# A change to a kernel

A Trainium2 kernel in raw Bass. Each change is traced through the code before it is run; then its result is given, and at the end why.

## The inputs

From the reference program:

~~~python
kernel_name = 'mk_prb_d1_jaxref_r4_c3cc49'
_drawn_inputs = setup_inputs
def setup_inputs(seed: int=0):
    np.random.seed(seed)
    _w = jnp.asarray
    def _L0_attn_setup():
        import jax, jax.numpy as jnp
        import numpy as np
        N_HEAD = 16
        N_EMBED = 512
        N_BLOCK = 512
        THETA = 10000.0
        def _rope_cos_sin(n_head, head_dim):
            freqs = THETA ** (-(jnp.arange(0, head_dim, 2, dtype=jnp.float32) / head_dim))
            t = jnp.arange(n_head, dtype=jnp.float32)
            ang = jnp.outer(t, freqs)
            return (jnp.cos(ang)[None, :, None, :], jnp.sin(ang)[None, :, None, :])
        def _apply_rope(x, cos, sin):
            B, H, T, hd = x.shape
            xp = x.reshape(B, H, T, hd // 2, 2)
            a, b = (xp[..., 0], xp[..., 1])
            out = jnp.stack([a * cos - b * sin, a * sin + b * cos], axis=-1)
            return out.reshape(B, H, T, hd)
        key = jax.random.key(seed)
        ks = jax.random.split(key, 5)
        E = N_EMBED
        x = jax.random.normal(ks[0], (2, 512, E), dtype=jnp.float32)
        s = 1.0 / np.sqrt(E)
        w_attn = jax.random.normal(ks[1], (E, 3 * E), dtype=jnp.float32) * s
        b_attn = jnp.zeros((3 * E,), dtype=jnp.float32)
        w_proj = jax.random.normal(ks[2], (E, E), dtype=jnp.float32) * s
        b_proj = jnp.zeros((E,), dtype=jnp.float32)
        return {'x': x, 'w_attn': w_attn, 'b_attn': b_attn, 'w_proj': w_proj, 'b_proj': b_proj}
    _L0_attn_in = _L0_attn_setup()
    def _L0_ffn_setup():
        import jax, jax.numpy as jnp
        import numpy as np
        TOP_K = 2
        key = jax.random.key(seed)
        k1, k2, k3, k4 = jax.random.split(key, 4)
        B, S, H, I, E = (2, 256, 512, 352, 8)
        hidden_states = jax.random.normal(k1, (B, S, H), dtype=jnp.float32)
        gate_w = jax.random.normal(k2, (E, H), dtype=jnp.float32) * (1.0 / np.sqrt(H))
        w1 = jax.random.normal(k3, (E, 2 * I, H), dtype=jnp.float32) * (1.0 / np.sqrt(H))
        w2 = jax.random.normal(k4, (E, H, I), dtype=jnp.float32) * (1.0 / np.sqrt(I))
        return {'hidden_states': hidden_states, 'gate_w': gate_w, 'w1': w1, 'w2': w2}
    _L0_ffn_in = _L0_ffn_setup()
    _d = {'L0_attn_x': _L0_attn_in['x'], 'L0_attn_w_attn': _L0_attn_in['w_attn'], 'L0_attn_b_attn': _L0_attn_in['b_attn'], 'L0_attn_w_proj': _L0_attn_in['w_proj'], 'L0_attn_b_proj': _L0_attn_in['b_proj'], 'L0_ffn_gate_w': _L0_ffn_in['gate_w'], 'L0_ffn_w1': _L0_ffn_in['w1'], 'L0_ffn_w2': _L0_ffn_in['w2']}
    _x0 = _d['L0_attn_x']
    _d['L0_attn_x'] = jax.random.normal(jax.random.fold_in(jax.random.key(seed), 1), (2, 1024, 512), dtype=_x0.dtype)
    del _x0
    return _d
def setup_inputs(seed=0):
    import zlib
    import numpy as np
    out = dict(_drawn_inputs(seed))
    spreads = {'L0_attn_b_attn': (0.0, 0.8), 'L0_attn_b_proj': (0.0, 0.1)}
    factors = {}
    for name, (base, spread) in spreads.items():
        noise = np.random.default_rng([zlib.crc32(name.encode()), seed]).standard_normal(out[name].shape)
        drawn = base * np.exp(spread * noise) if base else spread * noise
        out[name] = jnp.asarray(drawn.astype(out[name].dtype))
    for name, factor in factors.items():
        out[name] = (out[name] * factor).astype(out[name].dtype)
    return out
~~~

## The kernel

This version passes the check below. Parts that the changes do not touch are left out, as marked.

~~~python
import concourse.bass as bass
from concourse import mybir
import itertools
from contextlib import ExitStack
F32 = mybir.dt.float32
F32R = mybir.dt.float32r
BF16 = mybir.dt.bfloat16
U32 = mybir.dt.uint32
I32 = mybir.dt.int32
ALU = mybir.AluOpType
ACT = mybir.ActivationFunctionType
AX = mybir.AxisListType
P = 128
B, S, D = 2, 1024, 512
T = B * S
H, HD = 16, 32
DK = D // P
CH = 512
# ... lines 19 to 21 left out
E, I, TOPK = 8, 352, 2
# ... lines 23 to 28 left out
SLOT_TILES = T * TOPK // P + E - 1
# ... lines 30 to 34 left out
EARLY = S // P
RING_E = 3
I_TILES = [(0, 128), (128, 128), (256, 96)]
def as_f32(ap):
    return ap.bitcast(F32)
# ... lines 40 to 42 left out
    def sbuf(self, name, shape, dtype):
        return self.ctx.enter_context(self.nc.sbuf_tensor(name, shape, dtype))
    def psum(self, name, shape, dtype=F32):
        return self.ctx.enter_context(self.nc.psum_tensor(name, shape, dtype))
    def sem(self, name):
        return self.ctx.enter_context(self.nc.semaphore(name))
def project_qkv(nc, keep, scratch, x, w_attn, bias_qk, bias_qk_pair, bias_v, gate_t, rope_cos, rope_sin,
                rope_cos_col, rope_sin_col):
    ctx = ExitStack()
    with ctx:
        m = Memory(nc, ctx)
        HALF = D // 2
        GATE = 2 * D + HALF
        WC = 3 * D + E
        w_lo = m.sbuf("w_lo", [P, DK, WC], F32R)
        w_hi = m.sbuf("w_hi", [P, DK, WC], F32R)
        w_raw = m.sbuf("w_raw", [P, DK, WC], F32)
        cos_row = m.sbuf("cos_row", [P, D], F32)
        sin_row = m.sbuf("sin_row", [P, D], F32)
        turned = [keep["o_t"][:, i, :].rearrange("p (k n) -> p k n", n=D) for i in range(2)]
        turned_cos = keep["w_proj"]
# ... lines 64 to 74 left out
        xt_hi = [m.sbuf(f"xt_hi{i}", [P, DK, CH], F32R) for i in range(2)]
        xt_lo = [m.sbuf(f"xt_lo{i}", [P, DK, CH], F32R) for i in range(2)]
# ... lines 77 to 79 left out
        st_v = keep["o_t"][:, 2:4, :].rearrange("p g t -> p (g t)")[:, 0:TPC * VW].rearrange(
            "p (i a h d) -> p i a h d", a=TPC, h=PAIR + 1, d=HD)
        rows = keep["x_rows"]
# ... lines 83 to 100 left out
        order = [("turn", 0, k) for k in range(DK)]
        for c in range(NCH):
            order += [("v", c, v) for v in range(2 * TPC)]
            for i in range(QK_TILES):
                order.append(("qk", c, i))
                if i == AHEAD_AT and c + 1 < NCH:
                    order += [("turn", c + 1, k) for k in range(DK)]
# ... lines 108 to 139 left out
        def _(sp):
# ... lines 141 to 144 left out
            for to, at in ((2 * D, 2 * D), (GATE + E, 2 * D + HALF)):
                sp.dma_start(w_raw[:, :, to:to + HALF], w_view[:, :, at:at + HALF]).then_inc(w_in[0], 16)
# ... lines 147 to 153 left out
            for c in range(NCH):
# ... lines 155 to 158 left out
                for i in range(QK_TILES):
                    j = c * QK_TILES + i
                    sp.wait_ge(st_ready, j + 1)
                    sp.dma_start(qk_hi_view[i, :, c * CH:(c + 1) * CH], as_f32(st_hi[:, j % STG, :])).then_inc(st_free[j % STG], 16)
                    sp.dma_start(qk_lo_view[i, :, c * CH:(c + 1) * CH], as_f32(st_lo[:, j % STG, :])).then_inc(st_free[j % STG], 16)
# ... lines 164 to 168 left out
        def _(pool):
# ... lines 170 to 181 left out
            for i, (lo, hi) in enumerate(parts[1:]):
                pair = w_raw[:, :, lo:hi].rearrange("p k (n two) -> p k n two", two=2)
                t = turned[i].rearrange("p k (n two) -> p k n two", two=2)
                pool.wait_ge(w_in[1 + i], 16)
                for k in range(DK):
# ... lines 187 to 189 left out
            for c in range(1, NCH):
                pool.wait_ge(rstd_done, min(c, 2) + 1)
                for a in range(TPC):
                    t = c * TPC + a
                    nc.gpsimd.tensor_scalar(rows[:, t, 0:D], rows[:, t, 0:D], mean_var[:, t, 0:1], rstd[:, t:t + 1],
                                            ALU.subtract, ALU.mult).then_inc(xn_done, 1)
        @block.scalar
        def _(act):
# ... lines 198 to 205 left out
            def take_root(lo, hi, chunks):
                act.wait_ge(stats_done, chunks)
                nc.scalar.activation(root[:, lo:hi], mean_var[:, lo:hi, 1], ACT.Sqrt, bias=eps[:]).then_inc(root_done, 1)
            def turned_high(c, k):
                act.wait_ge(turn_full, c * DK + k + 1)
                if c > 1:
                    act.wait_ge(qk_full, (c - 1) * QK_TILES)
                nc.scalar.copy(xt_hi[c % 2][:, k, :], bank_of("turn", c, k)[:]).then_inc(xt_hi_done, 1)
            def qk_high(i):
                lo, hi = parts[1 + i]
                for k in range(DK):
                    act.wait_ge(sum_done, i * DK + k + 1)
                    nc.scalar.copy(w_hi[:, k, lo:hi], w_raw[:, k, lo:hi]).then_inc(wqk_hi_done, 1)
# ... lines 219 to 225 left out
            for k in range(DK):
                nc.scalar.copy(w_hi[:, k, 2 * D:WC], w_raw[:, k, 2 * D:WC]).then_inc(wv_hi_done, 1)
# ... lines 228 to 231 left out
            for c in range(NCH):
                for i in range(QK_TILES):
# ... lines 234 to 253 left out
                    if i == AHEAD_AT and c + 1 < NCH:
                        for k in range(DK):
                            turned_high(c + 1, k)
        @block.vector
        def _(dve):
            V = nc.vector
            n = [0]
            def link(ins):
                n[0] += 1
                ins.then_inc(chain, 1)
                dve.wait_ge(chain, n[0])
            def invert(lo, hi, number):
                r, v, t = rstd[:, lo:hi], mean_var[:, lo:hi, 1], newton[:, lo:hi]
                dve.wait_ge(root_done, number)
                link(V.reciprocal(r, root[:, lo:hi]))
                link(V.tensor_tensor(t, r, r, ALU.mult))
                link(V.scalar_tensor_tensor(t, v, EPS, t, ALU.add, ALU.mult))
                link(V.tensor_scalar(t, t, -0.5, 1.5, ALU.mult, ALU.add))
                V.tensor_tensor(r, r, t, ALU.mult).then_inc(rstd_done, 1)
            def statistics(c):
# ... lines 274 to 279 left out
                link(last)
# ... lines 281 to 283 left out
            def turned_low(c, k):
                dve.wait_ge(xt_hi_done, c * DK + k + 1)
                V.tensor_tensor(xt_lo[c % 2][:, k, :], bank_of("turn", c, k)[:], as_f32(xt_hi[c % 2][:, k, :]),
                                ALU.subtract).then_inc(xt_done, 1)
            def qk_cos(i):
                lo, hi = parts[1 + i]
                dve.wait_ge(w_in[1 + i], 16)
                V.tensor_tensor(turned_cos[:], w_raw[:, :, lo:hi], cos_row[:].unsqueeze(1).to_broadcast([P, DK, D]),
                                ALU.mult).then_inc(cos_done, 1)
            def qk_sum(i, k):
                lo, hi = parts[1 + i]
                if k == 0:
                    dve.wait_ge(cos_done, i + 1)
                dve.wait_ge(turn_done, i * DK + k + 1)
                V.tensor_tensor(w_raw[:, k, lo:hi], turned_cos[:, k, :], turned[i][:, k, :], ALU.add).then_inc(sum_done, 1)
            def qk_low(i, k):
                lo, hi = parts[1 + i]
                dve.wait_ge(wqk_hi_done, i * DK + k + 1)
                V.tensor_tensor(w_lo[:, k, lo:hi], w_raw[:, k, lo:hi], as_f32(w_hi[:, k, lo:hi]), ALU.subtract).then_inc(wqk_done, 1)
            def qk_split(i):
                for k in range(DK + 2):
                    if k < DK:
# ... lines 306 to 308 left out
            def values(c, v):
# ... lines 310 to 312 left out
                pairs = slice(half * H // PAIR // 2, (half + 1) * H // PAIR // 2)
# ... lines 314 to 318 left out
                V.tensor_tensor(st_v[:, pairs, a, 0:PAIR + 1:PAIR, :], bank[:, 0:HALF].rearrange(by_pair, h=PAIR, d=HD),
                                bias_v_row[:, half * HALF:(half + 1) * HALF].rearrange(by_pair, h=PAIR, d=HD),
                                ALU.add).then_inc(v_ready, 1)
# ... lines 322 to 326 left out
            def shift_logits(c):
                dve.wait_ge(v_ready, (c + 1) * 2 * TPC)
                link_in_chunk(c, 0, V.tensor_reduce(top1[:], logits[:], AX.X, ALU.max))
                V.tensor_tensor(shifted[:], logits[:], per_token(top1[:]), ALU.subtract).then_inc(shift_ready, 1)
            def choose(c):
                number = iter(range(1, CHOICE_LINKS))
                dve.wait_ge(expd_done, c + 1)
                link_in_chunk(c, next(number), V.tensor_reduce(denom[:, 0, :], expd[:], AX.X, ALU.add))
# ... lines 335 to 349 left out
                tiles = slice(c * TPC, (c + 1) * TPC)
                V.tensor_tensor(keep["both"][:, tiles, :], mask[:, 0], mask[:, 1], ALU.add)
                for j in range(TOPK):
                    V.tensor_copy(keep["mask"][:, j, tiles, :], mask[:, j])
                link_in_chunk(c, next(number), V.tensor_tensor(pair_sum[:, 0, :], best[:, :, 0], best[:, :, 1], ALU.add))
                link_in_chunk(c, next(number), V.reciprocal(pair_sum[:, 1, :], pair_sum[:, 0, :]))
                for j in range(TOPK):
                    last = V.tensor_tensor(keep["weight"][:, j, tiles], best[:, :, j], pair_sum[:, 1, :], ALU.mult)
# ... lines 358 to 366 left out
            for a in range(TPC // 2, TPC):
                V.tensor_scalar(rows[:, a, 0:D], rows[:, a, 0:D], mean_var[:, a, 0:1], rstd[:, a:a + 1],
                                ALU.subtract, ALU.mult).then_inc(xn_done, 1)
# ... lines 370 to 373 left out
            link(V.tensor_tensor(bias_rot, bias_col, cos_col, ALU.mult))
            V.tensor_tensor(bias_rot, bias_rot, bias_tmp, ALU.add).then_inc(bias_done, 2)
            for k in range(DK):
                dve.wait_ge(wv_hi_done, k + 1)
                V.tensor_tensor(w_lo[:, k, 2 * D:WC], w_raw[:, k, 2 * D:WC], as_f32(w_hi[:, k, 2 * D:WC]),
                                ALU.subtract).then_inc(wv_done, 1)
                turned_low(0, k)
            qk_cos(0)
            for c in range(NCH):
# ... lines 383 to 391 left out
                for i in range(QK_TILES):
# ... lines 393 to 396 left out
                    V.scalar_tensor_tensor(st_lo[:, j % STG, :], bank_of("qk", c, i)[:], bias_rot[:, i:i + 1],
                                           as_f32(st_hi[:, j % STG, :]), ALU.add, ALU.subtract).then_inc(st_ready, 1)
# ... lines 399 to 408 left out
                    if i == AHEAD_AT and c + 1 < NCH:
                        for k in range(DK):
                            turned_low(c + 1, k)
        @block.tensor
        def _(pe):
            def claim(*use):
                at = number_of[use]
                if at < RING:
                    return
                kind, c, i = order[at - RING]
                if kind == "turn":
                    pe.wait_ge(xt_done, c * DK + i + 1)
# ... lines 421 to 424 left out
            def turn(c):
                pe.wait_ge(xn_done, (c + 1) * TPC)
                for k in range(DK):
# ... lines 428 to 431 left out
            def value_terms(c, v, k):
                a, half = V_HALVES[v]
                cols = slice(GATE + E, WC) if half else slice(2 * D, GATE + E)
                out = bank_of("v", c, v)[:, 0:cols.stop - cols.start]
                hi, lo = xt_hi[c % 2][:, k, a * P:(a + 1) * P], xt_lo[c % 2][:, k, a * P:(a + 1) * P]
                nc.tensor.matmul(out, hi, w_hi[:, k, cols], start=(k == 0), stop=False)
                nc.tensor.matmul(out, hi, w_lo[:, k, cols], start=False, stop=False)
                return nc.tensor.matmul(out, lo, w_hi[:, k, cols], start=False, stop=(k == DK - 1))
            def values(c, group):
                for k in range(DK):
                    if c == 0:
                        pe.wait_ge(wv_done, k + 1)
                    pe.wait_ge(xt_done, c * DK + k + 1)
                    for v in group:
# ... lines 446 to 448 left out
                        if k == DK - 1:
                            last.then_inc(v_full, 1)
            def queries_keys(c, i):
                claim("qk", c, i)
                out = bank_of("qk", c, i)[:]
                cols = slice(i * P, (i + 1) * P)
                for k in range(DK):
                    if c == 0 and i % NG == 0:
                        pe.wait_ge(wqk_done, i // NG * DK + k + 1)
                    nc.tensor.matmul(out, w_hi[:, k, cols], xt_hi[c % 2][:, k, :], start=(k == 0), stop=False)
                    nc.tensor.matmul(out, w_hi[:, k, cols], xt_lo[c % 2][:, k, :], start=False, stop=False)
                    last = nc.tensor.matmul(out, w_lo[:, k, cols], xt_hi[c % 2][:, k, :], start=False, stop=(k == DK - 1))
# ... lines 461 to 474 left out
def route(nc, m, keep, count_banks):
    rank_ps, total_ps = count_banks
    iota_rows = m.sbuf("iota_rows", [P, NT], F32)
    iota_tile = m.sbuf("iota_tile", [1, SLOT_TILES], F32)
    before = m.sbuf("before", [P, P], BF16)
    ones = m.sbuf("ones16", [P, P], BF16)
    mask, both = keep["mask"], keep["both"]
    prefix = [m.sbuf(f"prefix{i}", [P, NT // 2 + NT, E], F32) for i in range(2)]
    over = m.sbuf("over", [P, E, NT], F32)
    tiles = m.sbuf("tiles", [P, E], F32)
# ... lines 485 to 489 left out
    passed = m.sbuf("passed", [1, SLOT_TILES, E], F32)
    owner = m.sbuf("owner", [1, 2, SLOT_TILES], F32)
    ends = m.sbuf("ends", [1, E], F32)
    slot_of = m.sbuf("slot_of", [1, SLOT_TILES], F32)
# ... lines 494 to 497 left out
    def pool_part(pool):
        nc.gpsimd.iota(iota_rows[:], pattern=[[P, NT]], base=0, channel_multiplier=0,
                       allow_small_or_imprecise_dtypes=True).then_inc(consts, 1)
        nc.gpsimd.iota(iota_tile[:], pattern=[[1, SLOT_TILES]], base=0, channel_multiplier=0,
# ... lines 502 to 504 left out
        nc.gpsimd.memset(before[:], 0.0).then_inc(pool_chain, 1)
        pool.wait_ge(pool_chain, 1)
        nc.gpsimd.affine_select(out=before[:], in_=before[:], compare_op=ALU.is_ge, fill=1.0, base=0,
                                pattern=[[-1, P]], channel_multiplier=1).then_inc(consts, 1)
    def pe_part(pe):
        pe.wait_ge(consts, 4)
        rows = both[:].rearrange("p a e -> p (a e)")
        nc.tensor.matmul(rank_ps[:, 0:NT * E], before[:], rows, start=True, stop=True).then_inc(counted, 1)
        nc.tensor.matmul(total_ps[:, 0:NT * E], ones[:], rows, start=True, stop=True).then_inc(counted, 1)
    def dve_part(dve):
        n = [0]
        def link(ins):
            n[0] += 1
            ins.then_inc(chain, 1)
            dve.wait_ge(chain, n[0])
        V = nc.vector
        for b in prefix:
            link(V.memset(b[:, 0:NT // 2, :], 0.0))
        dve.wait_ge(consts, 4)
        dve.wait_ge(counted, 2)
        link(V.tensor_copy(prefix[0][:, NT // 2:, :], total_ps[:, 0:NT * E].rearrange("p (a e) -> p a e", e=E)))
        at, step = 0, 1
        while step < NT:
            now, then = prefix[1 - at], prefix[at]
            link(V.tensor_tensor(now[:, NT // 2:, :], then[:, NT // 2:, :], then[:, NT // 2 - step:NT // 2 - step + NT, :], ALU.add))
            at, step = 1 - at, 2 * step
        upto_tile = prefix[at][:, NT // 2:, :]
        before_tile = prefix[at][:, NT // 2 - 1:NT // 2 - 1 + NT, :]
# ... lines 533 to 538 stand in the diff
        link(V.tensor_tensor(base[:], upto[:], tiles[:], ALU.subtract))
        link(V.scalar_tensor_tensor(place[:], base[:].unsqueeze(1).to_broadcast([P, NT, E]), float(P),
                                    before_tile, ALU.mult, ALU.add))
        link(V.tensor_tensor(place[:], rank_ps[:, 0:NT * E].rearrange("p (a e) -> p a e", e=E), place[:], ALU.add))
        for j in range(TOPK):
            last = V.tensor_tensor(picked[:, j], mask[:, j], place[:], ALU.mult)
        link(last)
        link(V.tensor_reduce(slot_f[:].rearrange("p j a -> p (j a)"), picked[:].rearrange("p j a e -> p (j a) e"), AX.X, ALU.add))
        V.tensor_copy(keep["slot"][:], slot_f[:]).then_inc(slots_done, 1)
    def dve_owners(dve):
        V = nc.vector
        n = [0]
        def link(ins):
            n[0] += 1
            ins.then_inc(owner_chain, 1)
            dve.wait_ge(owner_chain, n[0])
        link(V.tensor_tensor(passed[:], upto[0:1, :].unsqueeze(1).to_broadcast([1, SLOT_TILES, E]),
                             iota_tile[:].unsqueeze(2).to_broadcast([1, SLOT_TILES, E]), ALU.is_le))
        link(V.tensor_reduce(owner[:, 0, :], passed[:], AX.X, ALU.add))
        link(V.tensor_scalar(owner[:, 1, :], owner[:, 0, :], float(E - 1), None, ALU.min))
        V.tensor_copy(keep["tile_expert"][:], owner[:, 1, :])
        link(V.tensor_scalar(owner[:, 0, :], owner[:, 1, :], float(RING_E), -float(RING_E), ALU.is_ge, ALU.mult))
        link(V.tensor_tensor(slot_of[:], owner[:, 1, :], owner[:, 0, :], ALU.add))
        link(V.tensor_scalar(owner[:, 0, :], owner[:, 1, :], float(2 * RING_E), -float(RING_E), ALU.is_ge, ALU.mult))
        link(V.tensor_tensor(slot_of[:], slot_of[:], owner[:, 0, :], ALU.add))
        V.tensor_copy(keep["tile_slot"][:], slot_of[:])
        link(V.tensor_scalar(ends[:], upto[0:1, :], 1.0, None, ALU.add))
        V.tensor_copy(keep["expert_end"][:], ends[:]).then_inc(owners_done, 1)
    return pool_part, pe_part, dve_part, dve_owners, slots_done, owners_done
def experts(nc, keep, scratch, x, b_proj, w1_t, w2_t, out):
    ctx = ExitStack()
    with ctx:
        m = Memory(nc, ctx)
        o_t, tile_expert = keep["o_t"], keep["tile_expert"]
        w1 = m.sbuf("w1", [P, RING_E, DK, 2 * I], F32)
        w2 = m.sbuf("w2", [P, RING_E, len(I_TILES), D], F32)
        wp = keep["w_proj"]
        ident = m.sbuf("ident3", [P, P], F32)
# ... lines 577 to 583 stand in the diff
        y = m.sbuf("y", [P, 2, D], F32)
        tag = m.sbuf("tag", [P, 2, XW - D], F32)
        warm = m.sbuf("warm", [P, 1], F32)
        carrier = m.sbuf("carrier_y", [P, 2], F32)
        gu = [[m.psum(f"gu{r}{j}", [P, CH]) for j in range(2)] for r in range(2)]
        turn_ps, hid_ps = m.psum("turn_ps", [P, CH]), m.psum("hid_ps", [P, CH])
        down = [m.psum(f"down{r}", [P, CH]) for r in range(2)]
        ident_done, pool_chain = m.sem("ident3_done"), m.sem("pool_chain3")
        weights_in = [m.sem(f"weights_in{e}") for e in range(E)]
        expert_ready = m.sem("expert_ready")
        proj_full, res_done = m.sem("proj_full"), m.sem("res_done")
        rows_in = [m.sem(f"rows_in{r}") for r in range(2)]
        tag_in = [m.sem(f"tag_in{r}") for r in range(2)]
        acc_started = keep["acc_started"]
# ... lines 598 to 603 stand in the diff
        in_rows = scratch["routed"].rearrange("(a p) d -> a p d", p=P)
        acc_rows = scratch["acc"][0:T, :].rearrange("(a p) (g t) -> a p g t", p=P, t=P)
        block = ctx.enter_context(nc.Block())
        def run_tiles(engine, tile, tail=1):
            for i in range(4):
                tile(i, i % 2, i // 2)
            with engine.Fori(2, (SLOT_TILES - tail) // 2) as pairs:
                tile(pairs * 2, 0, pairs)
# ... lines 612 to 617 stand in the diff
            return isinstance(i, int) and i < 2
        @block.sync
        def _(sp):
            def load_weights(e):
                at = e % RING_E
                sp.dma_start(w1[:, at], w1_t[e].rearrange("(k p) n -> p k n", p=P)).then_inc(weights_in[e], 16)
                sp.dma_start(w2[:, at, 0:2, :], w2_t[e, 0:2 * P, :].rearrange("(k p) n -> p k n", p=P)).then_inc(weights_in[e], 16)
                sp.dma_start(w2[0:I - 2 * P, at, 2, :], w2_t[e, 2 * P:I, :]).then_inc(weights_in[e], 16)
            def announce(e):
                sp.wait_ge(weights_in[e], 3 * 16)
                sp.sem_inc(expert_ready, 1)
            for e in range(RING_E):
# ... lines 630 to 637 stand in the diff
                load_weights(e)
                announce(e)
            sp.wait_ge(added, 16 * SLOT_TILES)
            for b in range(B):
                sp.dma_start(out[b], scratch["acc"][b * S:(b + 1) * S, :]).then_inc(stored, 16)
            sp.wait_ge(stored, 16 * B)
        @block.gpsimd
        def _(pool):
            nc.gpsimd.memset(ident[:], 0.0).then_inc(pool_chain, 1)
            pool.wait_ge(pool_chain, 1)
            nc.gpsimd.affine_select(out=ident[:], in_=ident[:], compare_op=ALU.not_equal, fill=1.0, base=0,
                                    pattern=[[-1, P]], channel_multiplier=1).then_inc(ident_done, 1)
            def load_tag(i, r):
                pool.dma_start(tag[:, r:r + 1, :], in_rows[bass.ds(i, 1), :, D:XW].rearrange("a p d -> p a d")).then_inc(tag_in[r], 16)
            def tile(i, r, half):
                pool.wait_ge(y_read, i + 2)
                if past(i, 1):
                    pool.wait_ge(added, i * 16)
                if past(i, 2):
                    pool.wait_ge(carried, i - 1)
                nc.gpsimd.tensor_tensor(carrier[:, r:r + 1], ident[:, 0:1], ident[:, 0:1], ALU.mult).then_inc(carried, 1)
                pool.indirect_dma_start(out=scratch["acc"], out_offset=bass.IndirectOffsetOnAxis(
                    ap=tag[:, r, 0:1].bitcast(U32), axis=0), in_=y[:, r, :], in_offset=None, compute_op=ALU.add).then_inc(added, 16)
                if not (isinstance(i, int) and i == SLOT_TILES - 1):
                    load_tag(i + 1, 1 - r)
            load_tag(0, 0)
            pool.wait_ge(acc_started, 16 * NT)
            run_tiles(pool, tile)
            pool.wait_ge(added, 16 * SLOT_TILES)
        @block.scalar
        def _(act):
            def load_rows(i, r):
                act.dma_start(rows[:, r:r + 1, :], in_rows[bass.ds(i, 1), :, 0:D].rearrange("a p d -> p a d")).then_inc(rows_in[r], 16)
            def rows_to_sbuf(i, r):
# ... lines 672 to 678 stand in the diff
                if not early(i):
                    act.wait_ge(added, i * 16 - 16)
                nc.scalar.activation(y[:, r, :], down[r][:], ACT.Copy, scale=tag[:, r, 1:2]).then_inc(y_read, 1)
# ... lines 682 to 693 stand in the diff
            load_rows(0, 0)
            load_rows(1, 1)
            act.wait_ge(ident_done, 1)
# ... lines 697 to 702 stand in the diff
                act.wait_ge(res_done, a + 1)
                act.dma_start(acc_rows[at], o_t[:, :, at * P:(at + 1) * P]).then_inc(acc_started, 16)
            run_tiles(act, tile, 3)
            y_to_sbuf(SLOT_TILES - 2, 1, (SLOT_TILES - 2) // 2)
# ... lines 707 to 731 stand in the diff
        def _(pe):
            def turn_rows(i, r, half):
                pe.wait_ge(rows_in[r], (half + 1) * 16)
                if not (isinstance(i, int) and i == 0):
                    pe.wait_ge(turned_read, i)
# ... lines 737 to 747 stand in the diff
                if not (isinstance(i, int) and i == 0):
                    pe.wait_ge(hid_read, i)
                for k, (at, n) in enumerate(I_TILES):
                    last = nc.tensor.transpose(hid_ps[0:n, k * P:(k + 1) * P], hidden[r][:, at:at + n], ident[:])
                last.then_inc(hid_turned, 1)
            def down_product(i, r, e):
                pe.wait_ge(hid_read, i + 1)
                if not early(i):
                    pe.wait_ge(y_read, i)
                for k, (at, n) in enumerate(I_TILES):
                    last = nc.tensor.matmul(down[r][:], hidden_t[r][0:n, k, :],
# ... lines 759 to 791 stand in the diff
                    last = nc.tensor.matmul(gu[a % 2][a // 2 % 2][:], o_t[:, g, at * P:(at + 1) * P], wp[:, g, :],
# ... lines 793 to 801 stand in the diff
    ROUNDS = NG * SETS
    TQ = S // P
    NC = S // CH
    STACK = 3 * HD + 2
    HIGH_STEP = 8
    FIRST_LOAD = 4
    SENT_PER_ROUND = 5
    BIAS_ROUND = 10
    LEAD = 36
    TURN_LAG = 2
    LOW_LAG = 1
    steps = [(c, j) for c in range(NC) for j in range((c + 1) * TPC)]
    NS = len(steps)
    diagonals = [k for k, (c, j) in enumerate(steps) if j >= c * TPC]
# ... lines 816 to 827 left out
    def unit_at(slot):
        n, u = divmod(slot + LEAD, NU)
        return (n, u) if n < ROUNDS else None
    def turn_at(slot):
        n, rest = divmod(slot - TURN_SLOT, NU)
        return n if rest == 0 and 0 <= n < ROUNDS else None
    places = []
    for slot in range(-LEAD, SLOTS):
        if turn_at(slot) is not None:
            places.append(("turn", turn_at(slot), 0))
        if unit_at(slot) is not None:
            places.append(("unit", *unit_at(slot)))
    place_of = {what: at for at, what in enumerate(places)}
    ctx = ExitStack()
    with ctx:
# ... lines 843 to 860 left out
        o_t = keep["o_t"]
        res = keep["x_rows"][:, :, 0:D]
# ... lines 863 to 887 left out
        proj_full, res_done = m.sem("proj_early_full"), m.sem("res_early_done")
# ... lines 889 to 895 left out
        route_pool, route_pe, route_dve, route_owners, slots_done, owners_done = route(nc, m, keep, scores_t[0:2])
# ... lines 897 to 904 left out
        def last_stage_uses(span):
            last = PAIRS * (span + 1) * NC
            return [(slot, (last - 1 - slot) // STAGES + 1) for slot in range(STAGES)]
        def set_heads(n):
            i, g = set_of(n)
            first = g * HG + i % PAIRS * PAIR
            return i, i // PAIRS, slice(first, first + PAIR)
        def load_part(queue, n, part, number):
            i, b, heads = set_heads(n)
            stack, r, (hi0, hi1, lo) = ((q_st[i], 0, (0, 2, 1)), (k_st[i], 1, (0, 1, 2)))[part]
            at, name = ((hi0, "qk_hi"), (lo, "qk_lo"), (hi1, "qk_hi"))[number]
            queue.dma_start(as_f32(stack[at * HD:(at + 1) * HD, :, :]),
# ... lines 917 to 922 left out
        def _(sp):
            def rows(n):
                i, _ = set_of(n)
                sp.wait_ge(row_lo_done, n + 1)
                for at, row in ((3 * HD, row_hi), (3 * HD + 1, row_lo)):
                    sp.dma_start(as_f32(q_st[i][at:at + 1, :, :].rearrange("o h (i t) -> o (h i) t", t=P)),
                                 as_f32(row[:])).then_inc(row_in, 16)
            def sort_out(n, c):
                i, g = set_of(n)
                b, pair = i // PAIRS, i % PAIRS
                slot, _ = stage_of(n, c)
                sp.wait_ge(staged, n * NC + c + 1)
                for h in range(PAIR):
                    head = pair * PAIR + h
                    sp.dma_start(scratch["totals"][span_of(n), head:head + 1, c * CH:(c + 1) * CH],
                                 stage[slot][(h + 1) * HD:(h + 1) * HD + 1, :]).then_inc(stage_out[slot], 16)
                for h in range(PAIR):
                    head = pair * PAIR + h
                    sp.dma_start(o_t[head * HD:(head + 1) * HD, g, b * S + c * CH:b * S + (c + 1) * CH],
                                 stage[slot][3 * h * HD:(3 * h + 1) * HD, :]).then_inc(stage_out[slot], 16)
            def load_totals(span):
                for slot, uses in last_stage_uses(span):
                    sp.wait_ge(stage_out[slot], 16 * OUTS * uses)
# ... lines 946 to 978 left out
            for a in range(EARLY):
                sp.wait_ge(res_done, a + 1)
                sp.dma_start(acc_rows[a], o_t[:, :, a * P:(a + 1) * P]).then_inc(keep["acc_started"], 16)
        @block.gpsimd
        def _(pool):
            route_pool(pool)
            nc.gpsimd.iota(keep["x_rows"][:, :, D].bitcast(U32), pattern=[[P, NT]], base=0, channel_multiplier=1).then_inc(numbered, 1)
# ... lines 986 to 998 left out
            for i in range(SETS):
                nc.gpsimd.memset(as_f32(k_st[i][3 * HD:STACK, :, :]), -1.0).then_inc(minus_ones, 1)
            def scatter(number):
                j, a = divmod(number, NT)
                if a == 0:
                    if j:
                        pool.wait_ge(scattered, 16 * j * NT)
                    nc.gpsimd.tensor_copy(keep["x_rows"][:, :, D + 1], keep["weight"][:, j, :]).then_inc(weighted, 1)
                    pool.wait_ge(weighted, j + 1)
                pool.indirect_dma_start(out=scratch["routed"], out_offset=bass.IndirectOffsetOnAxis(
                    ap=keep["slot"][:, j, a:a + 1], axis=0), in_=keep["x_rows"][:, a, :], in_offset=None).then_inc(scattered, 16)
            def add_bias(a):
# ... lines 1011 to 1014 left out
                nc.gpsimd.tensor_tensor(res[:, a, :], res[:, a, :], bp[:], ALU.add).then_inc(biased, 1)
            sent = iter(range(TOPK * NT))
            pool.wait_ge(slots_done, 1)
            def scale_span(span):
                g, b = span // B, span % B
                part = o_t[:, g, b * S:(b + 1) * S]
                pool.wait_ge(share_rows_in, 16 * HG * (span + 1))
                for slot, uses in last_stage_uses(span):
                    pool.wait_ge(stage_out[slot], 16 * OUTS * uses)
                nc.gpsimd.tensor_tensor(part, part, share_rows[:], ALU.mult).then_inc(scaled, 1)
            for n in range(ROUNDS):
                for k in range(NS):
# ... lines 1027 to 1039 left out
                    if k == TPC and BIAS_ROUND <= n < BIAS_ROUND + EARLY // 2:
                        add_bias(2 * (n - BIAS_ROUND))
                        add_bias(2 * (n - BIAS_ROUND) + 1)
            for a in range(EARLY, NT):
# ... lines 1044 to 1049 left out
        def _(act):
            def row_high(n):
# ... lines 1052 to 1054 left out
                nc.scalar.copy(row_hi[:], mb[place_of["turn", n, 0] % RING][0:PAIR * TQ, 0:P]).then_inc(row_hi_done, 1)
            def stage_bank(n, c):
                slot, uses = stage_of(n, c)
                act.wait_ge(pv_done, n * NS + (c + 1) * (c + 2) // 2 * TPC)
                if uses:
                    act.wait_ge(stage_out[slot], 16 * OUTS * uses)
                nc.scalar.copy(stage[slot][:], o_acc[c][:]).then_inc(staged, 1)
# ... lines 1062 to 1073 left out
            for n in range(ROUNDS):
                if n == SETS:
                    act.dma_start(keep["w_proj"][:], w_proj.rearrange("(g p) d -> p g d", p=P)).then_inc(w_proj_in, 16)
                for k, (c, j) in enumerate(steps):
# ... lines 1078 to 1087 left out
                    if k < FIRST_LOAD and 0 <= (n - BIAS_ROUND + 1) * FIRST_LOAD + k < NT:
# ... lines 1089 to 1091 left out
                        act.dma_start(res[:, a, :], x[a // TQ, a % TQ * P:(a % TQ + 1) * P, :]).then_inc(res_in[a // 2], 16)
# ... lines 1093 to 1103 left out
        def _(dve):
            def unit(n, u):
# ... lines 1106 to 1111 left out
                if t // TPC == c:
                    nc.vector.tensor_tensor_reduce(out=masked_scores[bank][:, 0:w], in0=scores, in1=mask_m[:, CH - w:CH],
                                                   scale=1.0, scalar=NEG, op0=ALU.add, op1=ALU.max,
# ... lines 1115 to 1121 left out
            def row_low(n):
                dve.wait_ge(row_hi_done, n + 1)
                nc.vector.tensor_tensor(row_lo[:], mb[place_of["turn", n, 0] % RING][0:PAIR * TQ, 0:P], as_f32(row_hi[:]),
                                        ALU.subtract).then_inc(row_lo_done, 1)
# ... lines 1126 to 1130 left out
            def ahead(slot):
                if unit_at(slot) is not None:
                    n, u = unit_at(slot)
# ... lines 1134 to 1136 left out
                if turn_at(slot - LOW_LAG) is not None:
                    row_low(turn_at(slot - LOW_LAG))
            route_dve(dve)
            dve.wait_ge(consts, 4)
            for slot in range(-LEAD, 0):
                ahead(slot)
# ... lines 1143 to 1149 left out
            for a in range(EARLY):
                dve.wait_ge(proj_full, a + 1)
                dve.wait_ge(biased, a + 1)
                nc.vector.tensor_tensor(o_t[:, :, a * P:(a + 1) * P], proj_banks[a % len(proj_banks)][:].rearrange("p (g t) -> p g t", t=P),
                                        res[:, a, :].rearrange("p (g t) -> p g t", t=P), ALU.add).then_inc(res_done, 1)
# ... lines 1155 to 1157 left out
        def _(pe):
            def claim(at):
                if at < RING:
                    return
                what, n, u = places[at - RING]
# ... lines 1163 to 1166 left out
            def unit(n, u):
# ... lines 1168 to 1170 left out
                at = place_of["unit", n, u]
                if u == 0:
                    pe.wait_ge(qk_in[i], (g + 1) * 16 * QK_LOADS)
                claim(at)
                nc.tensor.matmul(mb[at % RING][:, 0:w], q_st[i][0:3 * HD, h, t * P:(t + 1) * P],
                                 k_st[i][0:3 * HD, h, c * CH:c * CH + w], start=True, stop=True).then_inc(m_full, 1)
            def turn(n):
                at = place_of["turn", n, 0]
                pe.wait_ge(mx_done, n + 1)
                claim(at)
                nc.tensor.transpose(mb[at % RING][0:PAIR * TQ, 0:P], mx[n % 2][:].rearrange("p h i -> p (h i)"), ident[:]).then_inc(turned, 1)
# ... lines 1182 to 1214 left out
            def ahead(slot):
                if turn_at(slot) is not None:
                    turn(turn_at(slot))
                if unit_at(slot) is not None:
                    unit(*unit_at(slot))
            route_pe(pe)
            pe.wait_ge(consts, 4)
            for slot in range(-LEAD, 0):
                ahead(slot)
# ... lines 1224 to 1244 left out
            for a in range(EARLY):
                if a >= len(proj_banks):
                    pe.wait_ge(res_done, a - len(proj_banks) + 1)
                for g in range(NG):
                    last = nc.tensor.matmul(proj_banks[a % len(proj_banks)][:], o_t[:, g, a * P:(a + 1) * P], keep["w_proj"][:, g, :],
                                            start=(g == 0), stop=(g == NG - 1))
                last.then_inc(proj_full, 1)
def attention_and_experts(nc, x, w_attn, bias_qk, bias_qk_pair, bias_v, w_proj, b_proj, gate_t, w1_t, w2_t,
                          rope_cos, rope_sin, rope_cos_col, rope_sin_col, out):
    scratch = {
        "qk_hi": nc.dram_tensor("qk_hi", [2 * D, T], F32).ap(),
        "qk_lo": nc.dram_tensor("qk_lo", [2 * D, T], F32).ap(),
# ... lines 1257 to 1263 left out
    with ctx:
        m = Memory(nc, ctx)
        keep = {
            "o_t": m.sbuf("o_t", [P, NG, T], F32),
            "w_proj": m.sbuf("w_proj", [P, NG, D], F32),
            "slot": m.sbuf("slot", [P, TOPK, NT], U32),
            "weight": m.sbuf("weight", [P, TOPK, NT], F32),
            "tile_expert": m.sbuf("tile_expert", [1, SLOT_TILES], I32),
            "x_rows": m.sbuf("x_rows", [P, NT, XW], F32),
            "expert_end": m.sbuf("expert_end", [1, E], I32),
            "tile_slot": m.sbuf("tile_slot", [1, SLOT_TILES], I32),
            "acc_started": m.sem("acc_started"),
        }
        with ExitStack() as until_attended:
            m = Memory(nc, until_attended)
            keep["mask"] = m.sbuf("mask", [P, TOPK, NT, E], F32)
            keep["both"] = m.sbuf("both", [P, NT, E], BF16)
            project_qkv(nc, keep, scratch, x, w_attn, bias_qk, bias_qk_pair, bias_v, gate_t, rope_cos, rope_sin,
# ... lines 1282 to 1315 left out
~~~

## The check

Each version is built for the chip and then run in the instruction-level simulator with its race detector on. The run must end, and the outputs must be finite and agree with the reference within bounds. A version can fail by a data race, a semaphore race, a deadlock, NaN or inf, wrong values, a read of memory that it has not written, or a refusal by the build. The simulator fills memory that was never written with NaN and refuses most reads of bytes that still belong to an earlier tile. The race detector takes semaphore waits and drains, with what follows from them, as order. Queue order serves between TensorE's matmuls and transposes, except in the row-tile case below; on another engine it does not order a compute instruction's write after an earlier compute instruction's read, whatever the distance. It also counts as data races, when nothing orders them, two engines on one PSUM bank and 32-partition quadrant, reads included; two matmuls from different row tiles of one tiling mode into one bank and quadrant; and two Pool instructions in which different Q7 cores both read or both write the same 16 partitions, the cores being counted from each operand's start partition. A wait on an engine's compute instruction covers its earlier compute instructions. Most reads of SBUF or PSUM bytes last written under another tensor's name are refused, padding included.

## Change 1, to the kernel above

~~~diff
--- before.py
+++ after.py
@@ -533,6 +533,7 @@
         link(V.tensor_tensor(over[:], upto_tile[:, NT - 1, :].unsqueeze(2).to_broadcast([P, E, NT]),
                              iota_rows[:].unsqueeze(1).to_broadcast([P, E, NT]), ALU.is_gt))
         link(V.tensor_reduce(tiles[:], over[:], AX.X, ALU.add))
+        link(V.tensor_scalar(tiles[:], tiles[:], 1.0, None, ALU.max))
         link(V.tensor_copy(upto[:, 0:1], tiles[:, 0:1]))
         for e in range(1, E):
             link(V.tensor_tensor(upto[:, e:e + 1], upto[:, e - 1:e], tiles[:, e:e + 1], ALU.add))
@@ -577,7 +578,10 @@
         LATE = NT - EARLY
         res = keep["x_rows"][:, :, 0:D]
         rows = m.sbuf("rows", [P, 2, D], F32)
-        rows_t = [m.sbuf(f"rows_t{r}", [P, D], F32) for r in range(2)]
+        rows_hi = [m.sbuf(f"rows_hi{r}", [P, D], F32R) for r in range(2)]
+        rows_lo = [m.sbuf(f"rows_lo{r}", [P, D], F32R) for r in range(2)]
+        w1_hi = [m.sbuf(f"w1_hi{r}", [P, DK, 2 * I], F32R) for r in range(2)]
+        w1_lo = [m.sbuf(f"w1_lo{r}", [P, DK, 2 * I], F32R) for r in range(2)]
         gated = m.sbuf("gated", [P, I], F32)
         hidden = [m.sbuf(f"hidden{r}", [P, I], F32) for r in range(2)]
         hidden_t = [m.sbuf(f"hidden_t{r}", [P, len(I_TILES), P], F32) for r in range(2)]
@@ -598,6 +602,8 @@
         added, stored = m.sem("added"), m.sem("stored")
         carried, warmed = m.sem("carried"), m.sem("silu_table_warmed")
         turned, turned_read = m.sem("rows_turned"), m.sem("rows_t_done")
+        rows_hi_done, w1_hi_done, w1_done = m.sem("rows_hi_done"), m.sem("w1_hi_done"), m.sem("w1_done")
+        tile_ready = m.sem("tile_ready")
         gu_full, silu_done, hidden_done = m.sem("gu_full"), m.sem("silu_done"), m.sem("hidden_done")
         hid_turned, hid_read = m.sem("hid_turned"), m.sem("hid_t_done")
         y_full, y_read = m.sem("y_full"), m.sem("y_read")
@@ -612,6 +618,12 @@
                 tile(pairs * 2 + 1, 1, pairs)
             for i in range(SLOT_TILES - tail, SLOT_TILES):
                 tile(i, i % 2, i // 2)
+        def expert_at(engine, i):
+            return engine.value_load(tile_expert[0:1, bass.ds(i, 1)], min_val=0, max_val=E - 1)
+        def slot_at(engine, i):
+            return engine.value_load(keep["tile_slot"][0:1, bass.ds(i, 1)], min_val=0, max_val=RING_E - 1)
+        def w1_rows(slot, k):
+            return w1[:, bass.ds(slot, 1), k, :].rearrange("p o n -> p (o n)")
         def past(i, least):
             return not isinstance(i, int) or i >= least
         def early(i):
@@ -630,8 +642,9 @@
                 if e:
                     sp.wait_ge(res_done, 3 * e)
                 load_weights(e)
-            for e in range(RING_E):
-                announce(e)
+                if e:
+                    announce(e - 1)
+            announce(RING_E - 1)
             for e in range(RING_E, E):
                 end = sp.value_load(keep["expert_end"][0:1, e - RING_E:e - RING_E + 1], min_val=1, max_val=SLOT_TILES + 1)
                 sp.wait_ge(y_read, end)
@@ -672,7 +685,15 @@
                 act.wait_ge(turned, i + 1)
                 if not early(i):
                     act.wait_ge(gu_full, 2 * (i - 1))
-                nc.scalar.copy(rows_t[r][:], turn_ps[:]).then_inc(turned_read, 1)
+                nc.scalar.copy(rows_hi[r][:], turn_ps[:]).then_inc(rows_hi_done, 1)
+            def up_weights_high(r, slot, ks):
+                for k in ks:
+                    nc.scalar.copy(w1_hi[r][:, k, :], w1_rows(slot, k)).then_inc(w1_hi_done, 1)
+            def await_up_weights(i):
+                if past(i, 2):
+                    act.wait_ge(gu_full, (i - 1) * 2)
+                act.wait_ge(tile_ready, i + 1)
+                return slot_at(act, i)
             def y_to_sbuf(i, r, half):
                 act.wait_ge(y_full, i + 1)
                 act.wait_ge(tag_in[r], half * 16 + 16)
@@ -682,12 +703,17 @@
             def tile(i, r, half):
                 if past(i, 2):
                     y_to_sbuf(i - 2, r, half - 1)
+                more = not (isinstance(i, int) and i == SLOT_TILES - 1)
+                if more:
+                    slot = await_up_weights(i + 1)
+                    up_weights_high(1 - r, slot, range(0, DK // 2))
                 act.wait_ge(gu_full, i * 2 + 1)
                 if past(i, 1):
                     act.wait_ge(hidden_done, i)
                 nc.scalar.activation(gated[:], gu[r][0][:, 0:I], ACT.Silu).then_inc(silu_done, 1)
-                if not (isinstance(i, int) and i == SLOT_TILES - 1):
+                if more:
                     rows_to_sbuf(i + 1, 1 - r)
+                    up_weights_high(1 - r, slot, range(DK // 2, DK))
                 if not (isinstance(i, int) and i + 3 >= SLOT_TILES):
                     load_rows(i + 3, 1 - r)
             act.sem_inc(y_read, 1)
@@ -697,6 +723,7 @@
             nc.scalar.activation(warm[:], ident[:, 0:1], ACT.Silu).then_inc(warmed, 1)
             for a in range(LATE):
                 if a == LATE - 1:
+                    up_weights_high(0, await_up_weights(0), range(DK))
                     rows_to_sbuf(0, 0)
                     load_rows(2, 0)
                 at = EARLY + a
@@ -707,25 +734,46 @@
             y_to_sbuf(SLOT_TILES - 1, 0, (SLOT_TILES - 1) // 2)
         @block.vector
         def _(dve):
-            for a in range(LATE):
-                at = EARLY + a
-                dve.wait_ge(proj_full, a + 1)
-                nc.vector.tensor_tensor(o_t[:, :, at * P:(at + 1) * P], gu[a % 2][a // 2 % 2][:].rearrange("p (g t) -> p g t", t=P),
-                                        res[:, at, :].rearrange("p (g t) -> p g t", t=P), ALU.add).then_inc(res_done, 1)
             def hidden_to_sbuf(i, r):
                 dve.wait_ge(hid_turned, i + 1)
                 if not early(i):
                     dve.wait_ge(y_full, i - 1)
                 nc.vector.tensor_copy(hidden_t[r][:, 0:2, :], hid_ps[:, 0:2 * P].rearrange("p (k t) -> p k t", t=P))
                 nc.vector.tensor_copy(hidden_t[r][0:I - 2 * P, 2, :], hid_ps[0:I - 2 * P, 2 * P:3 * P]).then_inc(hid_read, 1)
+            def rows_low(i, r):
+                dve.wait_ge(rows_hi_done, i + 1)
+                if not early(i):
+                    dve.wait_ge(gu_full, 2 * (i - 1))
+                nc.vector.tensor_tensor(rows_lo[r][:], turn_ps[:], as_f32(rows_hi[r][:]), ALU.subtract).then_inc(turned_read, 1)
+            def up_weights_low(i, r, slot, ks):
+                if past(i, 2):
+                    dve.wait_ge(gu_full, (i - 1) * 2)
+                for k in ks:
+                    dve.wait_ge(w1_hi_done, i * DK + (k + 1))
+                    nc.vector.tensor_tensor(w1_lo[r][:, k, :], w1_rows(slot, k), as_f32(w1_hi[r][:, k, :]), ALU.subtract).then_inc(w1_done, 1)
             def tile(i, r, half):
+                more = not (isinstance(i, int) and i == SLOT_TILES - 1)
+                if more:
+                    slot = slot_at(dve, i + 1)
+                    up_weights_low(i + 1, 1 - r, slot, range(0, DK // 2))
                 if not (isinstance(i, int) and i == 0):
                     hidden_to_sbuf(i - 1, 1 - r)
+                if more:
+                    rows_low(i + 1, 1 - r)
+                    up_weights_low(i + 1, 1 - r, slot, range(DK // 2, DK))
                 dve.wait_ge(silu_done, i + 1)
                 dve.wait_ge(gu_full, i * 2 + 2)
                 if not early(i):
                     dve.wait_ge(hid_turned, i - 1)
                 nc.vector.tensor_tensor(hidden[r][:], gu[r][1][:, 0:I], gated[:], ALU.mult).then_inc(hidden_done, 1)
+            for a in range(LATE):
+                at = EARLY + a
+                dve.wait_ge(proj_full, a + 1)
+                nc.vector.tensor_tensor(o_t[:, :, at * P:(at + 1) * P], gu[a % 2][a // 2 % 2][:].rearrange("p (g t) -> p g t", t=P),
+                                        res[:, at, :].rearrange("p (g t) -> p g t", t=P), ALU.add).then_inc(res_done, 1)
+                if a == LATE - 2:
+                    up_weights_low(0, 0, slot_at(dve, 0), range(DK))
+            rows_low(0, 0)
             run_tiles(dve, tile)
             hidden_to_sbuf(SLOT_TILES - 1, 0)
         @block.tensor
@@ -737,11 +785,14 @@
                 for k in range(DK):
                     last = nc.tensor.transpose(turn_ps[:, k * P:(k + 1) * P], rows[:, r, k * P:(k + 1) * P], ident[:])
                 last.then_inc(turned, 1)
-            def up(i, r, e, j):
+            def up(i, r, j):
+                out = gu[r][j][:, 0:I]
                 for k in range(DK):
-                    last = nc.tensor.matmul(gu[r][j][:, 0:I], rows_t[r][:, k * P:(k + 1) * P],
-                                            w1[:, bass.ds(e, 1), k, j * I:(j + 1) * I].rearrange("p o n -> p (o n)"),
-                                            start=(k == 0), stop=(k == DK - 1))
+                    hi, lo = (t[r][:, k * P:(k + 1) * P] for t in (rows_hi, rows_lo))
+                    cols = slice(j * I, (j + 1) * I)
+                    nc.tensor.matmul(out, hi, w1_hi[r][:, k, cols], start=(k == 0), stop=False)
+                    nc.tensor.matmul(out, hi, w1_lo[r][:, k, cols], start=False, stop=False)
+                    last = nc.tensor.matmul(out, lo, w1_hi[r][:, k, cols], start=False, stop=(k == DK - 1))
                 last.then_inc(gu_full, 1)
             def turn_hidden(i, r):
                 pe.wait_ge(hidden_done, i + 1)
@@ -759,33 +810,33 @@
                                             w2[0:n, bass.ds(e, 1), k, :].rearrange("p o n -> p (o n)"),
                                             start=(k == 0), stop=(k == len(I_TILES) - 1))
                 last.then_inc(y_full, 1)
-            def expert_of(i):
-                return pe.value_load(tile_expert[0:1, bass.ds(i, 1)], min_val=0, max_val=E - 1)
-            def slot_of(i):
-                return pe.value_load(keep["tile_slot"][0:1, bass.ds(i, 1)], min_val=0, max_val=RING_E - 1)
             def tile(i, r, half):
                 if past(i, 2):
-                    before = slot_of(i - 2)
-                e, slot = expert_of(i), slot_of(i)
-                if past(i, 2):
-                    down_product(i - 2, r, before)
+                    down_product(i - 2, r, slot_at(pe, i - 2))
+                if not (isinstance(i, int) and i == SLOT_TILES - 1):
+                    announce_tile(i + 1)
                 pe.wait_ge(turned_read, i + 1)
                 if past(i, 2):
                     pe.wait_ge(hidden_done, i - 1)
                 else:
                     pe.wait_ge(res_done, LATE)
-                pe.wait_ge(expert_ready, e + 1)
-                up(i, r, slot, 0)
+                pe.wait_ge(w1_done, i * DK + DK)
+                up(i, r, 0)
                 if past(i, 1):
                     turn_hidden(i - 1, 1 - r)
                 if not (isinstance(i, int) and i == SLOT_TILES - 1):
                     turn_rows(i + 1, 1 - r, half if r == 0 else half + 1)
-                up(i, r, slot, 1)
+                up(i, r, 1)
+            def announce_tile(i):
+                pe.wait_ge(expert_ready, expert_at(pe, i) + 1)
+                pe.sem_inc(tile_ready, 1)
             pe.wait_ge(ident_done, 1)
             for a in range(LATE):
                 at = EARLY + a
                 if a >= 4:
                     pe.wait_ge(res_done, a - 3)
+                if a == LATE - 2:
+                    announce_tile(0)
                 if a == LATE - 1:
                     turn_rows(0, 0, 0)
                 for g in range(NG):
@@ -793,9 +844,9 @@
                                             start=(g == 0), stop=(g == NG - 1))
                 last.then_inc(proj_full, 1)
             run_tiles(pe, tile)
-            down_product(SLOT_TILES - 2, 1, slot_of(SLOT_TILES - 2))
+            down_product(SLOT_TILES - 2, 1, slot_at(pe, SLOT_TILES - 2))
             turn_hidden(SLOT_TILES - 1, 0)
-            down_product(SLOT_TILES - 1, 0, slot_of(SLOT_TILES - 1))
+            down_product(SLOT_TILES - 1, 0, slot_at(pe, SLOT_TILES - 1))
 def attend(nc, keep, scratch, x, w_proj, b_proj):
     PAIRS = HG // PAIR
     SETS = B * PAIRS
~~~

### Trace

1. Hunks in order.
- `route`: one chained `tensor_scalar` max(1) on `tiles`.
- Buffers: `rows_t` goes; `rows_hi`, `rows_lo`, `w1_hi`, `w1_lo` arrive, two F32R copies each.
- Semaphores: `rows_hi_done`, `w1_hi_done`, `w1_done`, `tile_ready`.
- Helpers: `expert_at`, `slot_at`, `w1_rows`.
- SP: `announce(e-1)` follows `load_weights(e)`.
- ACT: `rows_hi` copy; `w1_hi` copies in two halves for tile i+1; a prologue at a = 7.
- DVE: `rows_low`, `up_weights_low`; the projection loop moves below the helpers and gains tile 0's low part at a = 6.
- PE: `up` becomes three F32R matmuls per k; `announce_tile(i+1)`; waits on `w1_done`.

2. Space per partition. Removed: 4096. Added: rows 8192, weights 4·4·704·4 = 45056. Growth 49152. The listed tensors: `o_t` 32768, `w_proj` 8192, `x_rows` about 33 KB, w1 33792, w2 18432, rows 4096, new 53248, y 4096, hidden, `hidden_t` and gated about 7.3 KB, ident 512. That is near 196 KB against about 208 KiB usable (the Trainium skill's SBUF page). The distance exceeds 5 KiB, so the new tensors fit on the printed figures.

3. Does max(1) overflow the slots? SLOT_TILES = 4096/128 + 7 = 39. With m nonempty experts the sum of ceilings is at most 32 + m − 1; the 8 − m forced tiles bring at most 39. `base` is `upto - tiles`, taken after the max, so it stays consistent. The op is in place but sits between two `link` waits.

4. Prologue, deadlock question. PE at a = 6 runs `announce_tile(0)`: `expert_ready >= 1`, as tile 0 is expert 0 now that every expert has a tile. SP announces 0 after `wait_ge(res_done, 3)` and `load_weights(1)`. `res_done` reaches 6 from a = 0..5, whose matmuls PE already issued. So PE passes and issues a = 6; DVE makes `res_done` 7, then blocks on `w1_hi_done`. ACT has passed a = 6 (`res_done` 7), enters a = 7, sees `tile_ready` 1 and copies four k, so `w1_hi_done` = 4. DVE finishes, and serves a = 7 once `proj_full` = 8. PE's a = 7 needs only `res_done >= 4` and rows. Then ACT's `rows_to_sbuf(0,0)` gets `turned` = 1. No cycle.

5. Is w1 loaded before ACT and DVE read it? SP waits 48 on `weights_in[e]`, increments `expert_ready`; PE waits, increments `tile_ready`; ACT waits `tile_ready >= i + 1`; DVE waits `w1_hi_done >= i*DK + k + 1`. DVE has no `tile_ready` wait of its own, but the chain reaches it through ACT's copy of the same tile. The increments are sequencer instructions following completed waits, not stand-ins for engine work.

6. Reload of a ring slot. SP waits `y_read >= end`, with end = upto + 1 and ACT's initial `sem_inc(y_read, 1)`. So y of the expert's last tile is done. That y follows its `y_full`, which follows `up`, which follows `w1_done >= i*DK + DK`; DVE's reads are done, and ACT's precede them. The w2 reads end before `y_full`. The removed wait `expert_ready, e + 1` in PE's tile guarded w2 as well; `announce_tile(i)` performs it on PE one tile sooner, so it still precedes `down_product(i)`.

7. Can announcing one tile early starve? PE tile(i) issues `down_product(i-2)`, then waits for expert e of tile i+1. With e ≥ 3, the slot's former owner e − 3 has its last tile at index i − 2 or below, because experts e−2 and e−1 own at least one tile each. Needed: y_read ≥ (i−2)+2 = i. ACT's tile(i) runs `y_to_sbuf(i - 2)` before `await_up_weights(i + 1)`. Its `added` wait is (i−2)·16 − 16, that is Pool tiles through i − 4, already possible. The max(1) line is what closes this.

8. Steady ring, i = 4. ACT: y(2); `gu_full >= 8` (tiles 0..3); `tile_ready >= 6`; w1_hi[1], k 0–1; `gu_full >= 9`; `hidden_done >= 4`; silu; `turned >= 6`; rows_hi[1]; k 2–3. DVE: low k 0–1 on `w1_hi_done` 21, 22; `hid_turned >= 4`; `rows_hi_done >= 6`; k 2–3 on 23, 24; `silu_done >= 5`; `gu_full >= 10`. PE: down(2), announce 5, `turned_read >= 5`, `hidden_done >= 3`, `w1_done >= 20`, up 0, turn_hidden(3) on `hidden_done >= 4`, turn_rows(5), up 1. `w1_done` 20 and `turned_read` 5 come from DVE tile 3. DVE's hidden(3) needs only PE and ACT tile 3 work. Every wait points to an earlier point.

9. Write-after-read on the doubled buffers. w1_hi[1] for tile 5 is rewritten after `gu_full >= 8`, beyond tile 3's 2·4 = 8 increments. DVE's own reads of w1_hi for tile 3 precede `w1_done`, hence `gu_full`. `up_weights_low` repeats the gu_full wait for w1_lo. `rows_to_sbuf(5)` and `rows_low(5)` also wait `2*(i-1)` = 8. For tiles 0 and 1 there is no earlier reader, and `past(i, 2)` and `early` drop the waits.

10. turn_ps bank: ACT and DVE now both read it. DVE's `wait_ge(rows_hi_done, i + 1)` orders its read after ACT's. `turned_read` moved from ACT to DVE; PE's `turn_rows(i+1)` waits `turned_read >= i + 1`, so both reads are over. ACT's later `load_rows` overwrites `rows`, guarded by `turned`.

11. gu banks: tiles 0 and 1 keep `res_done >= LATE`; later tiles keep `hidden_done >= i - 1`, which covers ACT's silu read too. DVE's moved projection loop still runs before `run_tiles`.

12. Ends. ACT runs tiles 4–35 in the loop, then 36–38; DVE and PE 4–37, then 38. The largest index read is 37 + 1 = 38. At i = 38 `more` is false and PE announces nothing. `w1_done` ends at 39·4 = 156, the value PE waits for.

13. Operands. The F32R tiles are written as F32R by ACT copy or DVE subtract, as `xt_hi`/`xt_lo` are in `project_qkv`. Outputs are 352 fp32 columns, 1408 bytes, within one 2 KiB bank. `rows_low` has one PSUM input, as VectorE requires. `start` is set only at k = 0's first product and `stop` at the last; each group owns its bank. hi·hi + hi·lo + lo·hi loses only the lo·lo term.

14. Semaphore meaning. `tile_ready` has PE alone, `expert_ready` SP alone, `w1_hi_done` and `rows_hi_done` ACT, `w1_done` and `turned_read` DVE. No wait can be met by another engine's increment.

15. Weighing. No fault was met. The riskiest access is the early read of a recycled w1 slot, closed by `wait_ge(expert_ready, ...)` with `tile_ready`, and kept free of a cycle by `ALU.max`. Remaining doubt concerns left-out tensors and builder limits. The forecast is a pass.

Verdict before the run: it passes the check (chance of passing: 86 in 100).

### Result

The version passed the check. It also gave the right result on a Trainium2 chip.

## Why change 1 passed

A near version deadlocked:

~~~text
DeadlockException: Deadlock detected!
simulate(): machine quiescent with 14 timeline(s) still parked — deadlock:
  Core 0: SP waits for DVE, DVE waits for PE, PE waits for SP.
  The program has branches, so an instruction said to be still to come may never run.
  Core 0: SP is stuck at I-7252 (DMACopy, kernel.py:635): res_done (Sem220) is 0 and must be >= 3. DVE I-7965 (TensorTensor, kernel.py:739) would add 1, but DVE is stuck at it; 7 more instructions would add to it.
  Core 0: DVE is stuck at I-7965 (TensorTensor, kernel.py:739): proj_full (Sem219) is 0 
~~~

From that version to this one (the hunks that bear on the fault; 4 others are left out):

~~~diff
--- before.py
+++ after.py
@@ -643,6 +643,7 @@
                     sp.wait_ge(res_done, 3 * e)
                 load_weights(e)
-            for e in range(RING_E):
-                announce(e)
+                if e:
+                    announce(e - 1)
+            announce(RING_E - 1)
             for e in range(RING_E, E):
                 end = sp.value_load(keep["expert_end"][0:1, e - RING_E:e - RING_E + 1], min_val=1, max_val=SLOT_TILES + 1)
@@ -830,9 +832,10 @@
                 pe.sem_inc(tile_ready, 1)
             pe.wait_ge(ident_done, 1)
-            announce_tile(0)
             for a in range(LATE):
                 at = EARLY + a
                 if a >= 4:
                     pe.wait_ge(res_done, a - 3)
+                if a == LATE - 2:
+                    announce_tile(0)
                 if a == LATE - 1:
                     turn_rows(0, 0, 0)
~~~

The easiest place to break is the prologue. PE now waits there for weights, while SP loads the later weights only after projection tiles are added: `sp.wait_ge(res_done, 3 * e)`.

In the near version PE ran `announce_tile(0)` before its projection loop. It needs `expert_ready` 1, which SP gave only after `load_weights(1)` and `load_weights(2)`. SP needs `res_done` 3, DVE needs `proj_full` 1, and PE had issued no projection matmul. The message shows this: I-7252 on SP waits with `res_done` 0 for 3, I-7965 on DVE has `proj_full` 0, and "PE waits for SP".

The passing version calls `announce_tile(0)` under `if a == LATE - 2`. LATE is 8, so PE has already issued a = 0 to 5 and `res_done` can reach 6. SP clears the wait for 3, loads, and runs `announce(0)`.

Moving `announce(e - 1)` into the SP loop releases expert 0 earlier, but alone would not help: `load_weights(1)` still precedes it and needs 3. With PE's move, the old SP order needs 6, which is also reachable (both mixes not run). The rule comes from code and message: a wait must not depend on work queued behind it on the same engine.

The trace in hindsight. Step 4 decided it: it ran PE, SP, DVE and ACT through a = 6 and 7 and found `res_done` able to reach 6, exactly what the near version lacked. Recounted and correct: 39 slots, growth 49152, DVE waits 21 to 24, `w1_done` 156, and `y_read` i in step 7. Step 15 puts the recycled w1 slot first, while the near failure lay in the prologue that step 4 had already closed. Step 2 rests partly on unprinted sizes, such as the row width behind "about 33 KB"; the successful build settles that doubt and the builder limits left open in step 15. The chip result also supports the values.

To carry over. When a change makes an engine wait early for a load that another queue issues only after that engine's own later output, count how much of that output is already issued before the wait, and compare it with the loader's threshold.
